# A change to a kernel

A Trainium2 kernel in raw Bass. Each change is traced through the code before it is run; then its result is given, and at the end why.

## The inputs

The reference program's inputs, by name, type and shape:

~~~text
x: float32 [1, 256, 256]
ctx_1024: float32 [1, 4096, 256]
mask_BxS2_bf1: bool [1, 4096]
L0_xattn_ln_x_g: float32 [256]
L0_xattn_ln_x_b: float32 [256]
L0_xattn_ln_l_g: float32 [256]
L0_xattn_ln_l_b: float32 [256]
L0_xattn_qn_g: float32 [64]
L0_xattn_kn_g: float32 [64]
L0_xattn_Wq: float32 [256, 1024]
L0_xattn_Wkv: float32 [256, 2048]
L0_xattn_Wout: float32 [1024, 256]
L0_xattn_bout: float32 [256]
L0_attn_Wq: float32 [256, 256]
L0_attn_bq: float32 [256]
L0_attn_Wk: float32 [256, 256]
L0_attn_bk: float32 [256]
L0_attn_Wv: float32 [256, 256]
L0_attn_bv: float32 [256]
L0_attn_Wo: float32 [256, 256]
L0_attn_bo: float32 [256]
L0_attn_Wfc: float32 [256, 256]
L0_attn_bfc: float32 [256]
L0_attn_proj: float32 [44, 16]
L0_ffn_Wg: float32 [256, 8]
L0_ffn_W1: float32 [8, 256, 1024]
L0_ffn_b1: float32 [8, 1024]
L0_ffn_W2: float32 [8, 1024, 256]
L0_ffn_b2: float32 [8, 256]
L0_ffn_Ws1: float32 [256, 1024]
L0_ffn_bs1: float32 [1024]
L0_ffn_Ws2: float32 [1024, 256]
L0_ffn_bs2: float32 [256]
~~~

## The kernel

This version passes the check below. Parts that the changes do not touch are left out, as marked.

~~~python
from contextlib import ExitStack
import concourse.bass as bass
from concourse import mybir
ALU = mybir.AluOpType
ACT = mybir.ActivationFunctionType
AX_X = mybir.AxisListType.X
F32 = mybir.dt.float32
F32R = mybir.dt.float32r
U32 = mybir.dt.uint32
P = 128
D = 256
KD = D // P
NQ = 256
# ... lines 14 to 17 left out
H = 16
DH = 64
INNER = H * DH
NPASS = H // 4
NU = NT // 2
STEPS = NPASS * NT
# ... lines 24 to 36 left out
FT = F // P
# ... lines 38 to 40 left out
class Turn:
    def __init__(self, c, per, i=None, ring=None):
        self.c, self.per, self.i, self.ring = c, per, i, ring or per
    def __add__(self, k):
        return Turn(self.c + k, self.per, self.i, self.ring)
    @property
    def n(self):
        return self.c if self.i is None else self.i * self.per + self.c
    @property
    def slot(self):
        return self.c % self.ring
    @property
    def lap(self):
        c = self.c // self.ring
        return c if self.i is None else self.i * (self.per // self.ring) + c
def run(eng, body, first, end, per):
    turns = (end - first) // per
    if turns > 1:
        with eng.Fori(0, turns) as i:
            for c in range(per):
                body(Turn(first + c, per, i))
        first += turns * per
    for c in range(first, end):
        body(Turn(c, per))
class PerformerWeights:
    def __init__(self, hold, sem):
        self.w = {name: hold(name, [P, KD, D]) for name in ("Wq", "Wk", "Wv", "Wo", "Wfc")}
# ... lines 68 to 75 left out
class ExpertWeights:
    def __init__(self, keep, sem):
        self.keep = keep
        self.w1_raw, self.w2_raw = [keep("w1_raw0", [P, KD, F])], [keep("w2_raw0", [P, FT, D])]
        self.b1 = keep("b1", [P, E + 1, FT])
        self.w1_in, self.w2_in = [sem(f"w1_in{b}") for b in range(2)], [sem(f"w2_in{b}") for b in range(2)]
        self.b1_in, self.numbered = sem("b1_in"), sem("numbered")
        self.w1_hi, self.w1_lo, self.w2_hi, self.w2_lo = sem("w1_hi"), sem("w1_lo"), sem("w2_hi"), sem("w2_lo")
    def rest(self, stay):
        self.w1_raw.append(stay("w1_raw1", [P, KD, F]))
# ... lines 86 to 90 left out
def wkv_view(a):
    return a["L0_xattn_Wkv"].rearrange("(k p) (s g n) -> g s p k n", p=P, s=2, g=NPASS)
def wq_view(a):
    return a["L0_xattn_Wq"].rearrange("(k p) (t n) -> t p k n", p=P, t=NPASS)
def perceiver_kernel(nc, a, out):
    with ExitStack() as outer:
        def sem(name):
            return outer.enter_context(nc.semaphore(name))
        def keep(name, shape, dt=F32):
            return outer.enter_context(nc.sbuf_tensor(name, shape, dt))
        x_res = keep("x_res", [P, QT, D])
        ident = keep("ident", [P, P])
        ones = keep("ones", [P, P])
# ... lines 104 to 114 stand in the diff
        last = nc.tensor.matmul(out, stationary(k, s), moving(k, m), start=n == 0, stop=n == len(terms) - 1)
    return last
# ... lines 117 to 123 stand in the diff
            return [ctx.enter_context(nc.sbuf_tensor(f"{name}{b}", shape, dt)) for b in range(n)]
        xn = ring(1, "xn", [P, NT, KD, 2, P], F32R)[0]
# ... lines 126 to 132 stand in the diff
        stats, mean_var = ring(2, "stats", [P, 2, 6]), ring(2, "mean_var", [P, 2, 2])
        var_eps, rstd, mean_off = ring(2, "var_eps", [P, 2]), ring(2, "rstd", [P, 2]), ring(2, "mean_off", [P, 1])
        z = ring(2, "z", [P, 2, D])
        affine = ring(2, "affine", [P, KD, 2, P])
        wq_raw = ring(1, "wq_raw", [P, KD, D])[0]
        wq = ring(1, "wq", [P, KD, 2, D], F32R)[0]
        q_sq, qn = ring(1, "q_sq", [P, 2 * 4, DH])[0], ring(1, "qn", [P, QT, 2, P])[0]
        q_ss, q_rms = ring(1, "q_ss", [P, 2 * 4])[0], ring(1, "q_rms", [P, 2 * 4])[0]
        q_parts = ring(2, "q_parts", [P, 2, 2, NQ], F32R)
        w_raw = ring(1, "w_raw", [P, KD, 2 * D])[0]
        w_quad = ring(2, "w_quad", [P, KD, 2, 2 * D], F32R)
        k_sq = ring(2, "k_sq", [P, 2, 2, DH])
        k_ss = ring(2, "k_ss", [P, 2, 2])
        k_rms = ring(2, "k_rms", [P, 2, 2])
        kn = ring(3, "kn", [P, 2, 2, DH])
        kt = ring(4, "kt", [P, 2, 2 * P], F32R)
        v = ring(6, "v", [P, 2, 2, DH])
        probs = ring(4, "probs", [P, 2, 2, NQ])
        probs_sum = ring(2, "probs_sum", [P, 2, 2, NQ])
        heads_out, inverse = [affine[b][:].rearrange("p k i n -> p k (i n)") for b in range(2)]
        inverse_q = ring(1, "inverse_q", [P, 2, QT, 2])[0]
        wout = ring(1, "wout", [P, 2, D])[0]
        bout = ring(1, "bout", [P, D])[0]
        kv_ps = [ctx.enter_context(nc.psum_tensor(f"kv_ps{b}", [P, 2, D], F32)) for b in range(2)]
        s_ps = [[ctx.enter_context(nc.psum_tensor(f"s_ps{h}{c}", [P, 2, NQ], F32)) for c in range(2)] for h in range(2)]
        o_ps = [ctx.enter_context(nc.psum_tensor(f"o_ps{b}", [P, 2, NQ], F32)) for b in range(2)]
# ... lines 159 to 161 left out
        ident_zeroed, const_done, ident_done, own = sem("ident_zeroed"), sem("const_done"), sem("ident_done"), sem("a_own")
# ... lines 163 to 172 left out
        wout_in, bout_in, bout_added = sem("wout_in"), sem("bout_in"), sem("bout_added")
        raw_done = sem("raw_done")
        kv_done, sq_done, ss_done, rms_done = sem("kv_done"), sem("sq_done"), sem("ss_done"), sem("rms_done")
        v_kept, kn_done, kt_done, kt_hi, kt_lo = sem("v_kept"), sem("kn_done"), sem("kt_done"), sem("kt_hi"), sem("kt_lo")
# ... lines 177 to 183 stand in the diff
                plan.append((1, (u - ahead) // 2))
            plan.append((0, u))
        taken = sum(g for g, _ in plan)
        plan += [(1, u) for u in range(taken, NU)] + [(g, u) for g in range(2, NPASS) for u in range(NU)]
# ... lines 188 to 224 left out
        def source(u):
            return x_res[:] if u == 0 else rows[(u + 1) // 2 % 3][:, (u + 1) % 2 * 2:(u + 1) % 2 * 2 + 2, :]
        def zt_ps(u, k):
            return (o_ps[1] if u <= 3 else s_ps[1][0])[:, k, :]
        def q_ps(t, i):
            return o_ps[t % 2][:, i, :]
        def totals_ps(g):
            return o_ps[g % 2]
        def y_ps(g):
            return o_ps[g % 2]
# ... lines 235 to 241 stand in the diff
            elif n < STEPS - 4:
                bank = s_ps[n % 4 // 2][n % 2]
            else:
                bank = (kv_ps[0], kv_ps[1], o_ps[0], o_ps[0])[n % 4]
# ... lines 246 to 258 left out
        @block.sync
        def _(sp):
# ... lines 261 to 266 left out
            def load_wout(g):
                sp.dma_start(wout[:], a["L0_xattn_Wout"][g * D:(g + 1) * D, :].rearrange("(j p) n -> p j n", p=P)).then_inc(wout_in, 16)
            def load_queries(t):
                sp.dma_start(wq_raw[:], wq_view(a)[t]).then_inc(wq_in, 16)
            sp.dma_start(x_res[:], a["x"].rearrange("o (j p) d -> p (o j) d", p=P)).then_inc(x_in, 16)
# ... lines 272 to 292 left out
            for name, tile in fw.w.items():
                sp.dma_start(tile[:], a["L0_attn_" + name].rearrange("(k p) n -> p k n", p=P)).then_inc(fw.w_in, 16)
            with nc.allow_non_contiguous_dma(reason="a vector onto partitions"):
                for name, tile in fw.columns.items():
                    sp.dma_start(tile[:], a["L0_attn_" + name].rearrange("(k p) -> p k", p=P)).then_inc(fw.bias_in, 16)
            for name, tile in fw.spread.items():
                sp.dma_start(tile[:], a["L0_attn_" + name].partition_broadcast(P)).then_inc(fw.bias_in, 16)
            sp.dma_start(ew.w1_raw[0][:], a["ffn_W1"][0].rearrange("(k p) f -> p k f", p=P)).then_inc(ew.w1_in[0], 16)
            sp.dma_start(ew.w2_raw[0][:], a["ffn_W2"][0].rearrange("(t p) n -> p t n", p=P)).then_inc(ew.w2_in[0], 16)
            sp.dma_start(ew.b1[:], a["ffn_b1"]).then_inc(ew.b1_in, 16)
            sp.wait_ge(fw.blocks_zeroed, 1)
            for h in range(H // KD):
                sp.dma_start(fw.proj_bd[DHP * h:DHP * (h + 1), h, :], a["L0_attn_proj"]).then_inc(fw.proj_in, 16)
            for g in range(2, NPASS):
# ... lines 307 to 310 left out
                sp.wait_ge(y_done, g - 1)
                load_wout(g - 1)
            sp.wait_ge(y_done, NPASS - 1)
            load_wout(NPASS - 1)
        @block.tensor
        def _(pe):
            def project(n):
# ... lines 318 to 329 left out
                part_products(nc, kv_ps[b][:].rearrange("p s n -> p (s n)"), lambda k, s: xn[:, t, k, s, :],
                              lambda k, s: w_quad[g % 2][:, k, s, :]).then_inc(kv_done, 1)
            def transpose_z(u):
# ... lines 333 to 338 left out
                for k in range(KD):
                    for i in range(2):
                        last = nc.tensor.transpose(zt_ps(u, k)[:, i * P:(i + 1) * P], z[u % 2][:, i, k * P:(k + 1) * P], ident[:])
                last.then_inc(zt_done, 1)
            def project_q(t):
# ... lines 344 to 347 left out
                else:
                    pe.wait_ge(y_added, t - 1)
# ... lines 350 to 353 left out
            def transpose_q(t):
                pe.wait_ge(qn_done, t + 1)
                for i in range(2):
                    for j in range(QT):
                        last = nc.tensor.transpose(q_ps(t, i)[:, j * P:(j + 1) * P], qn[:, j, i, :], ident[:])
                last.then_inc(qt_done, 1)
            def transpose_k(n):
# ... lines 361 to 368 left out
                for j in range(2):
                    last = nc.tensor.transpose(kt_ps(n)[:, j * P:(j + 1) * P], kn_at(n)[:, j].rearrange("p c d -> p (c d)"), ident[:])
                last.then_inc(kt_done, 1)
            def scores(n):
# ... lines 373 to 383 left out
                for j in range(2):
                    for term, (s, m) in enumerate(((0, 0), (0, 1), (1, 0))):
                        for c in range(2):
                            half = slice(c * DH, (c + 1) * DH)
                            last = nc.tensor.matmul(s_ps[b][c][:, j, :], kt_at(n)[half, s, j * P:(j + 1) * P],
# ... lines 389 to 391 left out
            def weight_v(n):
# ... lines 393 to 396 left out
                for j in range(2):
                    for c in range(2):
                        last = nc.tensor.matmul(o_ps[g % 2][c * DH:(c + 1) * DH, j, :], v_at(n)[:, j, c, :],
                                                probs_at(n)[:, j, c, :], start=t == 0 and j == 0,
                                                stop=t == NT - 1 and j == 1, skip_group_check=True)
                last.then_inc(pv_done, 1)
            def totals(g):
                pe.wait_ge(sum_done, 2 * (last_step(g) + 1))
                pe.wait_ge(kept_done, g + 1)
                for j in range(2):
                    for c in range(2):
                        last = nc.tensor.matmul(totals_ps(g)[c * DH:(c + 1) * DH, j, :], ones[:, 0:DH], probs_sum[g % 2][:, j, c, :],
                                                start=True, stop=True)
                last.then_inc(totals_done, 1)
            def project_out(g):
                pe.wait_ge(wout_in, 16 * (g + 1))
                pe.wait_ge(out_kept, 4 * (g + 1))
                for j in range(2):
                    for i in range(QT):
                        last = nc.tensor.matmul(y_ps(g)[:, i, :], heads_out[:, j, i * P:(i + 1) * P], wout[:, j, :],
                                                start=i == 0 and j == 0, stop=j == 1, skip_group_check=True)
                last.then_inc(y_done, 1)
            def last_heads():
                g = NPASS - 1
# ... lines 421 to 423 left out
                pe.wait_ge(wout_in, 16 * NPASS)
                for j in range(2):
                    for i in range(QT):
                        for c in range(2):
                            last = nc.tensor.matmul(totals_q(j)[:, i, c:c + 1], probs_sum[g % 2][:, j, c, i * P:(i + 1) * P], ones[:, 0:1],
                                                    start=True, stop=True, skip_group_check=True)
# ... lines 430 to 440 stand in the diff
            keep_busy(nc, s_ps[1][1][:, 0, 0:P], ident[:], ident[:], 12)
            project_q(0)
            transpose_z(1)
            project(0)
# ... lines 445 to 500 left out
            weight_v(e - 1)
            scores(e + 2)
            scores(e + 3)
            for n in range(e, e + 4):
# ... lines 505 to 511 stand in the diff
            for s in range(2):
                act.dma_start(w_raw[:, :, s * D:(s + 1) * D], wkv_view(a)[0, s]).then_inc(w_in, 16)
            with nc.allow_non_contiguous_dma(reason="a vector onto partitions"):
                for n, name in enumerate(("ln_x_g", "ln_x_b")):
# ... lines 516 to 518 left out
            nc.scalar.activation(unread[:], neg_half[:, 0:1], ACT.Exp)
# ... lines 520 to 545 left out
            def square_q(t):
                act.wait_ge(q_done, t + 1)
                nc.scalar.activation(q_sq[:].rearrange("p h d -> p (h d)"), o_ps[t % 2][:].rearrange("p i q -> p (i q)"), ACT.Square,
                                     scale=DH ** -0.5).then_inc(q_sq_done, 1)
            def keep_qt(t):
                act.wait_ge(qt_done, t + 1)
                nc.scalar.activation(q_parts[t % 2][:, :, 0, :], o_ps[t % 2][:], ACT.Copy, scale=gqk_col[:]).then_inc(qt_hi, 1)
            def square(n):
# ... lines 554 to 556 left out
                nc.scalar.activation(k_sq[n % 2][:].rearrange("p j c d -> p (j c d)"), kv_ps[n % 2][:, 0, :], ACT.Square,
                                     scale=DH ** -0.5).then_inc(sq_done, 1)
            def keep_raw(n):
                if kn_prior[n] is not None:
                    act.wait_ge(kt_done, kn_prior[n] + 1)
                nc.scalar.activation(kn_at(n).rearrange("p j c d -> p (j c d)"), kv_ps[n % 2][:, 0, :], ACT.Copy).then_inc(raw_done, 1)
            def keep_v(n):
# ... lines 564 to 567 left out
                nc.scalar.activation(v_at(n).rearrange("p j c d -> p (j c d)"), kv_ps[n % 2][:, 1, :],
# ... lines 569 to 578 left out
            def weights(n):
# ... lines 580 to 582 left out
                for c in range(2):
                    act.wait_ge(s_done, 2 * n + 1 + c)
                    nc.scalar.activation(probs_at(n)[:, :, c, :], s_ps[n % 2][c][:], ACT.Exp, bias=minus_bound[:]).then_inc(exp_done, 1)
            def keep_sums(g):
                act.wait_ge(pv_done, last_step(g) + 1)
                if g:
                    act.wait_ge(y_done, g)
                if g < NPASS - 1:
                    nc.scalar.activation(heads_out, o_ps[g % 2][:], ACT.Copy).then_inc(kept_done, 1)
                else:
                    for j in range(2):
                        nc.scalar.activation(heads_out[:, j, :], o_ps[g % 2][:, j, :], ACT.Copy).then_inc(kept_done, 1)
# ... lines 595 to 693 left out
        def _(dve):
            count = [0]
            def link(ins):
                count[0] += 1
                ins.then_inc(own, 1)
                dve.wait_ge(own, count[0])
# ... lines 700 to 725 left out
            def center(u):
# ... lines 727 to 729 left out
                nc.vector.tensor_scalar(z[b][:, 1, :], source(u)[:, 1, :], mean_var[b][:, 1, 0:1], rstd[b][:, 1:2],
                                        ALU.subtract, ALU.mult).then_inc(z_second, 1)
            def rest(u):
                dve.wait_ge(xn_hi, u + 1)
                tiles = xn[:, 2 * u:2 * u + 2].rearrange("p i k s n -> p k i s n")
                nc.vector.tensor_tensor(tiles[:, :, :, 1, :], affine[u % 2][:], tiles[:, :, :, 0, :].bitcast(F32), ALU.subtract).then_inc(xn_lo, 1)
            def queries_lo(t):
                dve.wait_ge(wq_hi, t + 1)
                nc.vector.tensor_tensor(wq[:, :, 1, :], wq_raw[:], wq[:, :, 0, :].bitcast(F32), ALU.subtract).then_inc(wq_lo, 1)
            def weights_lo(g, k):
                dve.wait_ge(w_hi, g + 1)
                nc.vector.tensor_tensor(w_quad[g % 2][:, k, 1, :], w_raw[:, k, :], w_quad[g % 2][:, k, 0, :].bitcast(F32),
                                        ALU.subtract).then_inc(w_lo, 1)
# ... lines 743 to 745 left out
            def scale_q(t):
                dve.wait_ge(q_rms_done, t + 1)
                nc.vector.scalar_tensor_tensor(qn[:].rearrange("p j i (c d) -> p (j i c) d", d=DH),
                                               q_rms[:].unsqueeze(2).to_broadcast([P, 2 * 4, DH]), 1.0 / RMS_FLOOR,
                                               o_ps[t % 2][:].rearrange("p j (h d) -> p (j h) d", d=DH), ALU.min, ALU.mult).then_inc(qn_done, 1)
            def qt_rest(t):
                dve.wait_ge(qt_hi, t + 1)
                nc.vector.scalar_tensor_tensor(q_parts[t % 2][:, :, 1, :], o_ps[t % 2][:], gqk_col[:], q_parts[t % 2][:, :, 0, :].bitcast(F32),
                                               ALU.mult, ALU.subtract).then_inc(qt_lo, 1)
            def scale_k(n):
# ... lines 756 to 759 left out
                else:
# ... lines 761 to 763 left out
                    k_rows = kv_ps[n % 2][:, 0, :].rearrange("p (j c d) -> p j c d", j=2, d=DH)
# ... lines 765 to 783 left out
            def kt_rest(n):
                dve.wait_ge(kt_hi, n + 1)
                nc.vector.tensor_tensor(kt_at(n)[:, 1, :], kt_ps(n), kt_at(n)[:, 0, :].bitcast(F32), ALU.subtract).then_inc(kt_lo, 1)
            def normalise(g, part):
# ... lines 788 to 793 left out
                nc.vector.tensor_tensor(heads_out[:, j, half], heads_out[:, j, half], inverse[:, j, half], ALU.mult).then_inc(out_kept, 1)
            def add_out(g):
                dve.wait_ge(y_done, g + 1)
                if g:
                    dve.wait_ge(y_added, g)
                nc.vector.tensor_tensor(x_res[:], x_res[:], y_ps(g)[:], ALU.add).then_inc(y_added, 1)
            def add_heads():
                added = NPASS - 1
                dve.wait_ge(y_added, added)
                for j in range(2):
# ... lines 804 to 818 stand in the diff
            dve.wait_ge(w_in, 32)
            nc.vector.tensor_copy(w_quad[0][:, :, 0, :], w_raw[:]).then_inc(w_hi, 1)
            queries_lo(0)
            statistics(1)
# ... lines 823 to 907 left out
            for e in range(FIRST, STEPS - 4, 4):
# ... lines 909 to 931 left out
                if e == FIRST:
                    dve.wait_ge(bout_in, 16)
                    nc.vector.tensor_tensor(x_res[:], x_res[:], bout[:].unsqueeze(1).to_broadcast([P, QT, D]), ALU.add).then_inc(bout_added, 1)
# ... lines 935 to 958 left out
        @block.gpsimd
        def _(pool):
            def root(n):
# ... lines 962 to 964 left out
                nc.gpsimd.tensor_tensor(k_rms[n % 2][:].rearrange("p i c -> p (i c)"), k_ss[n % 2][:].rearrange("p i c -> p (i c)"),
                                        neg_half[:, 0:4], ALU.pow).then_inc(rms_done, 1)
            def root_of(u):
# ... lines 968 to 976 left out
                nc.gpsimd.tensor_tensor(rstd[u % 2][:], var_eps[u % 2][:], neg_half[:, 0:2], ALU.pow).then_inc(root_done, 1)
            def root_q(t):
                pool.wait_ge(q_ss_done, t + 1)
                nc.gpsimd.tensor_tensor(q_rms[:], q_ss[:], neg_half[:, 0:8], ALU.pow).then_inc(q_rms_done, 1)
            nc.gpsimd.memset(neg_half[:], -0.5).then_inc(const_done, 1)
            nc.gpsimd.memset(ident[:], 0.0).then_inc(ident_zeroed, 1)
            pool.wait_ge(ident_zeroed, 1)
            nc.gpsimd.affine_select(out=ident[:], in_=ident[:], compare_op=ALU.not_equal, fill=1.0,
# ... lines 985 to 988 left out
            nc.gpsimd.memset(ones[:], 1.0).then_inc(const_done, 1)
# ... lines 990 to 997 left out
            nc.gpsimd.memset(fw.proj_bd[:], 0.0).then_inc(fw.blocks_zeroed, 1)
            nc.gpsimd.memset(fw.diag_bd[:], 0.5 * DHP ** -0.5).then_inc(fw.blocks_started, 1)
            nc.gpsimd.memset(fw.pair_mask[:], 1.0).then_inc(fw.blocks_started, 1)
            for m in range(FIRST // 2):
# ... lines 1002 to 1009 left out
                if m == 10:
                    pool.wait_ge(fw.blocks_started, 2)
                    for k, (tile, pattern, rows_of) in enumerate(((fw.diag_bd, [[-DHP, H // KD]], DHP), (fw.pair_mask, [[-M, 2], [0, VW]], M))):
                        nc.gpsimd.affine_select(out=tile[:], in_=tile[:], compare_op=ALU.is_ge, fill=0.0, base=0,
                                                pattern=pattern, channel_multiplier=1).then_inc(fw.blocks_half, 1)
                        pool.wait_ge(fw.blocks_half, 1 + k)
                        nc.gpsimd.affine_select(out=tile[:], in_=tile[:], compare_op=ALU.is_ge, fill=0.0, base=rows_of - 1,
                                                pattern=[[-s, c] for s, c in pattern], channel_multiplier=-1).then_inc(fw.blocks_done, 1)
# ... lines 1018 to 1026 left out
def row_norm(nc, dve, own, eps_done, root_done, src, dst, stats, mean_var, var_eps, rstd):
    for j in range(QT):
        last = nc.vector.bn_stats(stats[:, j, :], src[:, j, :])
    last.then_inc(own, 1)
    dve.wait_ge(own, 1)
    for j in range(QT):
        last = nc.vector.bn_aggr(mean_var[:, j, :], stats[:, j, :])
    last.then_inc(own, 1)
    dve.wait_ge(own, 2)
    nc.vector.tensor_scalar_add(var_eps[:], mean_var[:, :, 1], LN_EPS).then_inc(eps_done, 1)
    dve.wait_ge(root_done, 1)
    for j in range(QT):
# ... lines 1039 to 1045 stand in the diff
    with ExitStack() as ctx:
        def sb(name, shape, dt=F32):
            return ctx.enter_context(nc.sbuf_tensor("f_" + name, shape, dt))
        w, columns, spread = fw.w, fw.columns, fw.spread
        stats, mean_var, var_eps, rstd = sb("stats", [P, QT, 6]), sb("mean_var", [P, QT, 2]), sb("var_eps", [P, QT]), sb("rstd", [P, QT])
        z, zt = sb("z", [P, QT, D]), sb("zt", [P, KD, NQ])
        proj_bd, diag_bd, pair_mask = fw.proj_bd, fw.diag_bd, fw.pair_mask
# ... lines 1053 to 1065 left out
        ps = ctx.enter_context(nc.psum_tensor("f_ps", [P, 8, 512], F32))
        own, eps_done, root_done, z_done, zt_done, zt_kept = (
# ... lines 1068 to 1072 left out
        key_tops, key_top, key_top_all = sem("f_key_tops"), sem("f_key_top"), sem("f_key_top_all")
        k_less, q_less, k_shifted, q_shifted = sem("f_k_less"), sem("f_q_less"), sem("f_k_shifted"), sem("f_q_shifted")
        k_feats, q_feats = sem("f_k_feats"), sem("f_q_feats")
        context_done, qp_done, context_kept, qp_kept = (
# ... lines 1077 to 1083 stand in the diff
            return ps[:, 2 * j:2 * j + 2, 360:360 + P]
        def bank(n, j, half):
            return (4 if n == QUERY else 0) + 2 * j + half
        def exponents(n, j):
# ... lines 1088 to 1091 left out
        def diagonal(n):
            b = bank(n, 0, 0)
            return ps[:, b:b + 4, EW:EW + HH]
        def head_rows(g):
# ... lines 1096 to 1101 stand in the diff
        def _(pool):
            pool.wait_ge(eps_done, 1)
            nc.gpsimd.tensor_tensor(rstd[:], var_eps[:], neg_half[:, 0:QT], ALU.pow).then_inc(root_done, 1)
            pool.wait_ge(ew.w1_hi, 1)
            pool.wait_ge(zt_kept, 1)
            pool.wait_ge(proj_split, 1)
            nc.gpsimd.tensor_tensor(ew.w1_first[:, :, 1, :], ew.w1_raw[0][:], ew.w1_first[:, :, 0, :].bitcast(F32),
                                    ALU.subtract).then_inc(ew.w1_lo, 1)
            pool.wait_ge(key_top, 1)
            nc.gpsimd.partition_all_reduce(top_key[:, 1, :], top_key[:, 0, :], P, bass.bass_isa.ReduceOp.max).then_inc(key_top_all, 1)
            nc.gpsimd.iota(ew.number[:], [[1, E]], base=0, channel_multiplier=0).then_inc(ew.numbered, 1)
        @block.tensor
        def _(pe):
            def busy(bank, count):
                keep_busy(nc, ps[:, bank, 0:D], ident[:], w["Wq"][:, 0, :], count)
# ... lines 1117 to 1122 left out
            def exponents_of(n, parts_done, done):
                for j in range(QT):
                    for half in range(KD):
                        if j == 0:
                            pe.wait_ge(parts_done, half + 1)
                        b = ps[:, bank(n, j, half)]
                        part_products(nc, b[:, 0:EW], lambda k, s: qk_t[:, n, half, s, j * P:(j + 1) * P],
                                      lambda k, s: proj_p[:, s, :], 1)
                        last = nc.tensor.matmul(b[:, EW:EW + HH], qk_sq[:, n, half, j * P:(j + 1) * P],
# ... lines 1132 to 1138 stand in the diff
                    last = nc.tensor.transpose(ps[:, k, j * P:(j + 1) * P], z[:, j, k * P:(k + 1) * P], ident[:])
            last.then_inc(zt_done, 1)
            busy(7, 2)
            pe.wait_ge(zt_kept, 1)
            transposed(KEY, "Wk", k_done)
            transposed(QUERY, "Wq", q_done)
            pe.wait_ge(proj_split, 1)
            pe.wait_ge(fw.blocks_done, 2)
# ... lines 1147 to 1157 left out
            busy(5, 2)
            for j in range(QT):
                pe.wait_ge(q_shifted, 2)
                pe.wait_ge(q_feats, j + 1)
                for g in range(NPAIR):
                    at = g * NQ + j * P
                    last = nc.tensor.transpose(ps[0:PAIR, 4 + at // 512, at % 512:at % 512 + P],
                                               feats[:, QUERY, j, g * PAIR:(g + 1) * PAIR], ident[:])
# ... lines 1166 to 1168 left out
            for j in range(QT):
                nc.tensor.matmul(ps[0:PAIR, 0, 0:NPAIR * 2 * VW], feat_eps[:], v_one[:, j].rearrange("p h d -> p (h d)"),
                                 start=j == 0, stop=False, skip_group_check=True)
            for j in range(QT):
                pe.wait_ge(k_feats, j + 1)
                for g in range(NPAIR):
                    last = nc.tensor.matmul(ps[0:PAIR, 0, g * 2 * VW:(g + 1) * 2 * VW], feats[:, KEY, j, g * PAIR:(g + 1) * PAIR],
                                            v_one[:, j, 2 * g:2 * g + 2, :].rearrange("p h d -> p (h d)"),
                                            start=False, stop=j == QT - 1, skip_group_check=True)
            last.then_inc(context_done, 1)
            busy(1, 1)
            pe.wait_ge(qp_kept, 1)
            pe.wait_ge(context_kept, 1)
            for half in range(KD):
                for g in range(4 * half, 4 * half + 4):
                    last = nc.tensor.matmul(ps[head_rows(g), 1 + half, 0:NQ], k_ctx[:, g].rearrange("f c d -> f (c d)"),
                                            qp_t[:, g * NQ:(g + 1) * NQ], start=True, stop=True, skip_group_check=True,
# ... lines 1186 to 1188 left out
            for half in range(KD):
                for g in range(4 * half, 4 * half + 4):
                    last = nc.tensor.matmul(ps[head_rows(g), 3 + half, 0:NQ], kv_ctx[:, g].rearrange("f c d -> f (c d)"),
                                            qp_t[:, g * NQ:(g + 1) * NQ], start=True, stop=True, skip_group_check=True,
                                            tile_position=(0, 32 * (g % 4)))
                last.then_inc(o_done, 1)
            for j in range(QT):
                nc.tensor.matmul(fc_ps(j), ones[0:1, :], spread["bfc"][0:1, :], start=True, stop=False)
            for k in range(KD):
# ... lines 1198 to 1203 left out
                if k == 0:
                    busy(3, 2)
            for k in range(KD):
                pe.wait_ge(ht_kept, k + 1)
                for j in range(QT):
                    last = nc.tensor.matmul(fc_ps(j), h_t[:, k, j * P:(j + 1) * P], w["Wfc"][:, k, :],
# ... lines 1210 to 1218 stand in the diff
            nc.scalar.activation(ew.w2_first[:, :, 0, :], ew.w2_raw[0][:], ACT.Copy).then_inc(ew.w2_hi, 1)
            act.wait_ge(fw.bias_in, 16 * 5)
            def parts(n, name, done, kept):
                for half in range(KD):
# ... lines 1223 to 1234 left out
            act.wait_ge(ew.w1_in[1], 16)
            nc.scalar.activation(ew.w1_second[:, :, 0, :], ew.w1_raw[1][:], ACT.Copy).then_inc(ew.w1_hi, 1)
# ... lines 1237 to 1240 left out
        @block.vector
        def _(dve):
            flat = proj_bd[:].rearrange("p h m -> p (h m)")
            for j in range(QT):
                last = nc.vector.bn_stats(stats[:, j, :], x_res[:, j, :])
            last.then_inc(own, 1)
            dve.wait_ge(own, 1)
            for j in range(QT):
                last = nc.vector.bn_aggr(mean_var[:, j, :], stats[:, j, :])
            last.then_inc(own, 1)
            dve.wait_ge(own, 2)
            nc.vector.tensor_scalar_add(var_eps[:], mean_var[:, :, 1], LN_EPS).then_inc(eps_done, 1)
            dve.wait_ge(fw.proj_in, 16 * HH)
# ... lines 1254 to 1256 left out
            for j in range(QT):
                last = nc.vector.tensor_scalar(z[:, j, :], x_res[:, j, :], mean_var[:, j, 0:1], rstd[:, j:j + 1], ALU.subtract, ALU.mult)
# ... lines 1259 to 1264 left out
            nc.vector.tensor_tensor(proj_p[:, 1, :], flat, proj_p[:, 0, :].bitcast(F32), ALU.subtract).then_inc(proj_split, 1)
            nc.vector.memset(v_one[:], 1.0).then_inc(ones_set, 1)
            dve.wait_ge(fw.bias_in, 16 * 5)
            def lo_parts(n, name, kept, done):
                for half in range(KD):
                    dve.wait_ge(kept, half + 1)
                    nc.vector.scalar_tensor_tensor(qk_t[:, n, half, 1, :], qt_ps(n, half), columns[name][:, half:half + 1],
                                                   qk_t[:, n, half, 0, :].bitcast(F32), ALU.add, ALU.subtract).then_inc(done, 1)
            def shift(n, j, done):
                nc.vector.tensor_tensor(feats[:, n, j].rearrange("p (k h m) -> p k h m", k=KD, m=M), exponents(n, j),
                                        less[:, n, 2 * j:2 * j + 2].unsqueeze(3).to_broadcast([P, KD, HH, M]), ALU.subtract).then_inc(done, 1)
# ... lines 1276 to 1286 left out
            last.then_inc(own, 1)
            dve.wait_ge(own, 3)
# ... lines 1289 to 1309 left out
            dve.wait_ge(fw.blocks_done, 2)
# ... lines 1311 to 1321 left out
            dve.wait_ge(ew.w1_hi, 2)
            dve.wait_ge(ew.w1_lo, 1)
            nc.vector.tensor_tensor(ew.w1_second[:, :, 1, :], ew.w1_raw[1][:], ew.w1_second[:, :, 0, :].bitcast(F32),
                                    ALU.subtract).then_inc(ew.w1_lo, 1)
# ... lines 1326 to 1334 stand in the diff
    FH = FT // 2
    with ExitStack() as ctx:
        def sb(name, shape, dt=F32):
            return ctx.enter_context(nc.sbuf_tensor("e_" + name, shape, dt))
        def pair(name, shape, dt=F32):
            return [sb(f"{name}{b}", shape, dt) for b in range(2)]
        w1_raw, w2_raw = ew.w1_raw, ew.w2_raw
        b1 = pair("b1_now", [P, FT])
        w1 = [ew.w1_first, ew.w1_second]
        w2 = [ew.w2_first, sb("w2_second", [P, FT, 2, D], F32R)]
        b2 = sb("b2", [E1, D])
# ... lines 1346 to 1356 left out
        share = sb("share", [P, QT, E1])
        share_t = sb("share_t", [E1, NQ])
        act_f = sb("act_f", [P, FT, NQ])
        act_p = sb("act_p", [P, 2, FT, NQ], F32R)
        h_ps = ctx.enter_context(nc.psum_tensor("e_h_ps", [P, FT, NQ], F32))
        y_ps = [ctx.enter_context(nc.psum_tensor(f"e_y_ps{b}", [P, QT, D], F32)) for b in range(2)]
        gate_ps = ctx.enter_context(nc.psum_tensor("e_gate_ps", [P, 512], F32))
        bias_ps = ctx.enter_context(nc.psum_tensor("e_bias_ps", [P, QT, D], F32))
        w1_in, w2_in, w1_hi, w1_lo, w2_hi, w2_lo = ew.w1_in, ew.w2_in, ew.w1_hi, ew.w1_lo, ew.w2_hi, ew.w2_lo
        b1_kept, b2_in, wg_in = sem("e_b1_kept"), sem("e_b2_in"), sem("e_wg_in")
        own, eps_done, root_done, z_done, zt_done, zt_kept = (
            sem("e_own"), sem("e_eps_done"), sem("e_root_done"), sem("e_z_done"), sem("e_zt_done"), sem("e_zt_kept"))
        zp_hi, zp_done, logits_done, neg_done, gate_exp_done = (
            sem("e_zp_hi"), sem("e_zp_done"), sem("e_logits_done"), sem("e_neg_done"), sem("e_gate_exp_done"))
        share_done, share_t_done, share_t_kept, bias_done = (
            sem("e_share_done"), sem("e_share_t_done"), sem("e_share_t_kept"), sem("e_bias_done"))
# ... lines 1373 to 1383 stand in the diff
                e = bass.ds(t.n, 1)
                sp.wait_ge(w1_lo, t.n - 1)
                sp.dma_start(w1_raw[t.slot][:], a["ffn_W1"][e].rearrange("e (k p) f -> p (e k) f", p=P)).then_inc(w1_in[t.slot], 16)
                sp.wait_ge(w2_lo, t.n - 1)
                sp.dma_start(w2_raw[t.slot][:], a["ffn_W2"][e].rearrange("e (t p) n -> p (e t) n", p=P)).then_inc(w2_in[t.slot], 16)
            run(sp, load, 2, E1, 2)
            rows_out = out.rearrange("o (j p) d -> j p (o d)", p=P)
            for j in range(QT):
                sp.wait_ge(row_added, j + 1)
                sp.dma_start(rows_out[j], x_res[:, j, :]).then_inc(stored, 16)
            sp.wait_ge(stored, 16 * QT)
        @block.gpsimd
        def _(pool):
            pool.wait_ge(eps_done, 1)
            nc.gpsimd.tensor_tensor(rstd[:], var_eps[:], neg_half[:, 0:QT], ALU.pow).then_inc(root_done, 1)
            def lo1(t):
                pool.wait_ge(w1_hi, t.n + 1)
                nc.gpsimd.tensor_tensor(w1[t.slot][:, :, 1, :], w1_raw[t.slot][:], w1[t.slot][:, :, 0, :].bitcast(F32),
                                        ALU.subtract).then_inc(w1_lo, 1)
                biases(t)
            def biases(t):
                nc.gpsimd.tensor_copy(b1[t.slot][:], ew.b1[:, bass.ds(t.n, 1), :].rearrange("p e f -> p (e f)")).then_inc(b1_kept, 1)
            pool.wait_ge(ew.b1_in, 16)
# ... lines 1407 to 1422 stand in the diff
                for k in range(KD):
                    last = nc.tensor.matmul(gate_ps[:, j * E:(j + 1) * E], zt[:, k, j * P:(j + 1) * P], wg[:, k, :],
                                            start=k == 0, stop=k == KD - 1)
            last.then_inc(logits_done, 1)
            pe.wait_ge(zp_done, 1)
            def up(t):
                pe.wait_ge(w1_lo, t.n + 1)
                for b in range(BANKS):
                    if t.c >= 1:
                        pe.wait_ge(silu_done, t.n * BANKS + (b + 1 - BANKS))
                    for f in range(b * FB, (b + 1) * FB):
                        last = part_products(nc, h_ps[:, f, :], lambda k, s: w1[t.slot][:, k, s, f * P:(f + 1) * P],
                                             lambda k, s: zp[:, k, s, :])
                    last.then_inc(up_done, 1)
            def down(t):
# ... lines 1438 to 1441 left out
                for half in range(2):
                    pe.wait_ge(act_lo, t.n * 2 + (1 + half))
                    terms = [(f, s, m) for f in range(half * FH, (half + 1) * FH) for s, m in ((0, 0), (0, 1), (1, 0))]
                    for j in range(QT):
                        for n, (f, s, m) in enumerate(terms):
                            last = nc.tensor.matmul(y_ps[b][:, j, :], act_p[:, s, f, j * P:(j + 1) * P], w2[b][:, f, m, :],
                                                    start=half == 0 and j == 0 and n == 0,
                                                    stop=half == 1 and n == len(terms) - 1, skip_group_check=True)
                    last.then_inc(down_done, 1)
            def last_down(t):
# ... lines 1452 to 1454 left out
                for half in range(2):
                    pe.wait_ge(act_lo, t.n * 2 + (1 + half))
# ... lines 1457 to 1467 left out
            up(Turn(0, 2))
            up(Turn(1, 2))
            pe.wait_ge(share_done, 1)
            for j in range(QT):
                last = nc.tensor.transpose(bias_ps[0:E1, j, 0:P], share[:, j, :], ident[:])
            last.then_inc(share_t_done, 1)
            down(Turn(0, 2))
# ... lines 1475 to 1479 left out
            run(pe, turn, 2, E1, 2)
            last_down(Turn(E1 - 1, 2))
        @block.scalar
        def _(act):
            def hi1(t):
# ... lines 1485 to 1487 left out
                nc.scalar.activation(w1[t.slot][:, :, 0, :], w1_raw[t.slot][:], ACT.Copy).then_inc(w1_hi, 1)
# ... lines 1489 to 1493 left out
            def silu(t):
                act.wait_ge(b1_kept, t.n + 1)
                for b in range(BANKS):
                    act.wait_ge(up_done, t.n * BANKS + (b + 1))
                    if t.c >= 1 and b % (BANKS // 2) == 0:
                        act.wait_ge(act_lo, t.n * 2 + (b // (BANKS // 2) - 1))
                    for f in range(b * FB, (b + 1) * FB):
                        last = nc.scalar.activation(act_f[:, f, :], h_ps[:, f, :], ACT.Silu, bias=b1[t.slot][:, f:f + 1])
# ... lines 1502 to 1515 left out
            silu(Turn(0, 2))
            hi2(Turn(1, 2))
            run(act, turn, 1, E1 - 1, 2)
            silu(Turn(E1 - 1, 2))
        @block.vector
        def _(dve):
            row_norm(nc, dve, own, eps_done, root_done, x_res, z, stats, mean_var, var_eps, rstd).then_inc(z_done, 1)
            count = [NORM_LINKS]
            def link(ins):
                count[0] += 1
                ins.then_inc(own, 1)
                dve.wait_ge(own, count[0])
            def lo2(t):
                dve.wait_ge(w2_hi, t.n + 1)
                nc.vector.tensor_tensor(w2[t.slot][:, :, 1, :], w2_raw[t.slot][:], w2[t.slot][:, :, 0, :].bitcast(F32), ALU.subtract).then_inc(w2_lo, 1)
            def split_act(t):
                for half in range(2):
# ... lines 1533 to 1538 left out
                    nc.vector.tensor_tensor(act_p[:, 1, tiles], act_f[:, tiles], act_p[:, 0, tiles].bitcast(F32), ALU.subtract).then_inc(act_lo, 1)
            def add(t):
# ... lines 1541 to 1543 left out
                for j in range(QT):
                    last = nc.vector.scalar_tensor_tensor(x_res[:, j, :], y_ps[t.slot][:, j, :], share[:, j, bass.ds(t.n, 1)],
                                                          x_res[:, j, :], ALU.mult, ALU.add)
# ... lines 1547 to 1558 left out
            nc.vector.tensor_tensor(zp[:, :, 1, :], zt[:], zp[:, :, 0, :].bitcast(F32), ALU.subtract).then_inc(zp_done, 1)
# ... lines 1560 to 1563 left out
            dve.wait_ge(ew.numbered, 1)
            link(nc.vector.tensor_copy(number_f[:], ew.number[:]))
# ... lines 1566 to 1579 left out
                    link(nc.vector.tensor_scalar(picked[:, j, c, :], number_f[:], best_f[:, j, c:c + 1],
                                                 two[:, j, 2 + c:3 + c], ALU.is_equal, ALU.mult))
                last = nc.vector.tensor_tensor(share[:, j, 0:E], picked[:, j, 0, :], picked[:, j, 1, :], ALU.add)
            last.then_inc(share_done, 1)
            lo2(Turn(0, 2))
# ... lines 1585 to 1590 stand in the diff
            link(nc.vector.tensor_tensor(x_res[:], x_res[:], bias_ps[:], ALU.add))
            add(Turn(0, 2))
            lo2(Turn(2, 2))
            run(dve, turn, 2, E1 - 1, 2)
            split_act(Turn(E1 - 1, 2))
            add(Turn(E1 - 2, 2))
            dve.wait_ge(added, E1 - 1)
            for j in range(QT):
                if j == 0:
                    dve.wait_ge(first_rows, 1)
                else:
                    dve.wait_ge(down_done, 2 * E1)
                nc.vector.scalar_tensor_tensor(x_res[:, j, :], last_ps(j), share[:, j, E1 - 1:E1],
                                               x_res[:, j, :], ALU.mult, ALU.add).then_inc(row_added, 1)
# ... lines 1605 to 1616 left out
def laid_out(np, inputs):
    arrays = {name: np.ascontiguousarray(x) for name, x in inputs.items()}
    arrays["mask_BxS2_bf1"] = np.ascontiguousarray(arrays["mask_BxS2_bf1"].reshape(CT, P).T)
    for name in ("Wq", "Wk", "Wv", "Wo", "Wfc", "proj"):
        arrays["L0_attn_" + name] = np.ascontiguousarray(arrays["L0_attn_" + name].T)
    for name in ("W1", "b1", "W2", "b2"):
        own, shared = arrays.pop("L0_ffn_" + name), arrays.pop(f"L0_ffn_{name[0]}s{name[1]}")
        arrays["ffn_" + name] = np.concatenate([own, shared[None]])
    arrays["ffn_b1"] = np.ascontiguousarray(arrays["ffn_b1"].reshape(E + 1, FT, P).transpose(2, 0, 1))
    return arrays
~~~

## The check

Each version is built for the chip and then run in the instruction-level simulator with its race detector on. The run must end, and the outputs must be finite and agree with the reference within bounds. A version can fail by a data race, a semaphore race, a deadlock, NaN or inf, wrong values, a read of memory that it has not written, or a refusal by the build. The simulator fills memory that was never written with NaN and refuses most reads of bytes that still belong to an earlier tile.

## Change 1, to the kernel above

~~~diff
--- before.py
+++ after.py
@@ -104,11 +104,13 @@
         neg_half = keep("neg_half", [P, QT * H])
         fw = PerformerWeights(lambda name, shape, dt=F32: keep("f_" + name, shape, dt), sem)
         ew = ExpertWeights(keep, sem)
-        attention(nc, sem, a, x_res, ident, ones, neg_half, fw, ew)
+        block = outer.enter_context(nc.Block())
+        attended, performed = sem("attended"), sem("performed")
+        attention(nc, sem, block, a, x_res, ident, ones, neg_half, fw, ew, attended)
         with ExitStack() as scope:
             ew.rest(lambda name, shape, dt=F32: scope.enter_context(nc.sbuf_tensor(name, shape, dt)))
-            performer(nc, sem, a, x_res, ident, ones, neg_half, fw, ew)
-            experts(nc, sem, a, x_res, out, ident, neg_half, ew)
+            performer(nc, sem, block, a, x_res, ident, ones, neg_half, fw, ew, attended, performed)
+            experts(nc, sem, block, a, x_res, out, ident, neg_half, fw, ew, performed)
 def part_products(nc, out, stationary, moving, kd=KD):
     terms = [(k, s, m) for k in range(kd) for s, m in ((0, 0), (0, 1), (1, 0))]
     for n, (k, s, m) in enumerate(terms):
@@ -117,7 +119,7 @@
 def keep_busy(nc, out, stationary, moving, count):
     for _ in range(count):
         nc.tensor.matmul(out, stationary, moving, start=True, stop=True, skip_group_check=True)
-def attention(nc, sem, a, x_res, ident, ones, neg_half, fw, ew):
+def attention(nc, sem, block, a, x_res, ident, ones, neg_half, fw, ew, attended):
     FIRST = 2 * NU + 2
     with ExitStack() as ctx:
         def ring(n, name, shape, dt=F32):
@@ -126,7 +128,7 @@
         tile_mask, mask_raw = ring(1, "tile_mask", [P, NT])[0], ring(1, "mask_raw", [P, CT], mybir.dt.uint8)[0]
         minus_bound, bound = ring(1, "minus_bound", [P, 1])[0], ring(1, "bound", [P, DH + 2])[0]
         gains = ring(1, "gains", [P, 2, 2, KD])[0]
-        unread = ring(1, "unread", [P, 1])[0]
+        unread, ended = ring(1, "unread", [P, 1])[0], ring(1, "ended", [P, 1])[0]
         gq, gqk = ring(1, "gq", [P, 2, DH])[0], ring(1, "gqk", [P, DH])[0]
         gq_col, gqk_col = ring(1, "gq_col", [P, 2])[0], ring(1, "gqk_col", [P, 1])[0]
         rows = ring(3, "rows", [P, GT, D])
@@ -177,7 +179,6 @@
         s_done, exp_done, sum_done, pv_done = sem("s_done"), sem("exp_done"), sem("sum_done"), sem("pv_done")
         kept_done, totals_done, inverse_done, out_kept, y_done, y_added = (
             sem("kept_done"), sem("totals_done"), sem("inverse_done"), sem("out_kept"), sem("y_done"), sem("y_added"))
-        block = ctx.enter_context(nc.Block())
         ahead, plan = 17, []
         for u in range(NU):
             if u >= ahead and (u - ahead) % 2 == 0:
@@ -235,7 +236,7 @@
         def totals_q(j):
             return kv_ps[j][:].rearrange("p s n -> p (s n)")[:, 0:QT * 2].rearrange("p (i c) -> p i c", i=QT)
         def head_ps(j, c, i):
-            return s_ps[j][c][:, i, :]
+            return (s_ps[i][c] if j == 0 else o_ps[c] if i == 0 else s_ps[0][c])[:, 0, :]
         def kt_ps(n):
             if n < FIRST:
                 bank = s_ps[0][n % 2]
@@ -430,11 +431,14 @@
                     last.then_inc(totals_done, 1)
                     pe.wait_ge(kept_done, NPASS + j)
                     for i in range(QT):
+                        if j:
+                            pe.wait_ge(kept_done, NPASS + 1)
+                        if j and i:
+                            pe.wait_ge(y_added, NPASS - 1 + 3)
                         for c in range(2):
                             half = slice(c * DH, (c + 1) * DH)
-                            last = nc.tensor.matmul(head_ps(j, c, i), heads_out[half, j, i * P:(i + 1) * P], wout[half, j, :],
-                                                    start=True, stop=True, skip_group_check=True)
-                    last.then_inc(y_done, 1)
+                            nc.tensor.matmul(head_ps(j, c, i), heads_out[half, j, i * P:(i + 1) * P], wout[half, j, :],
+                                             start=True, stop=True, skip_group_check=True).then_inc(y_done, 1)
             pe.wait_ge(ident_done, 1)
             keep_busy(nc, s_ps[1][1][:, 0, 0:P], ident[:], ident[:], 14)
             transpose_z(0)
@@ -505,7 +509,7 @@
                 weight_v(n)
             last_heads()
             pe.wait_ge(fw.w_in, 16 * len(fw.w))
-            keep_busy(nc, o_ps[0][:, 0, :], ident[:], fw.w["Wq"][:, 0, :], 4)
+            keep_busy(nc, kv_ps[0][:, 0, :], ident[:], fw.w["Wq"][:, 0, :], 2)
         @block.scalar
         def _(act):
             act.dma_start(wq_raw[:], wq_view(a)[0]).then_inc(wq_in, 16)
@@ -804,15 +808,16 @@
                     dve.wait_ge(totals_done, NPASS + j)
                     nc.vector.reciprocal(inverse_q[:, j], totals_q(j)).then_inc(inverse_done, 1)
                     dve.wait_ge(inverse_done, 4 * (NPASS - 1) + j + 1)
-                    dve.wait_ge(y_done, NPASS + j)
                     for c in range(2):
                         for i in range(QT):
+                            dve.wait_ge(y_done, NPASS - 1 + 4 * j + 2 * i + c + 1)
                             if j or c:
                                 dve.wait_ge(y_added, added - 1)
                             nc.vector.scalar_tensor_tensor(x_res[:, i, :], head_ps(j, c, i), inverse_q[:, j, i, c:c + 1], x_res[:, i, :],
                                                            ALU.mult, ALU.add).then_inc(y_added, 1)
                             added += 1
                 dve.wait_ge(y_added, added)
+                nc.vector.memset(ended[:], 0.0).then_inc(attended, 1)
             statistics(0)
             offset(0)
             center(0)
@@ -1039,7 +1044,7 @@
         last = nc.vector.tensor_scalar(dst[:, j, :], src[:, j, :], mean_var[:, j, 0:1], rstd[:, j:j + 1],
                                        ALU.subtract, ALU.mult)
     return last
-def performer(nc, sem, a, x_res, ident, ones, neg_half, fw, ew):
+def performer(nc, sem, block, a, x_res, ident, ones, neg_half, fw, ew, attended, performed):
     HH = H // KD
     EW = HH * M
     QUERY, KEY = 0, 1
@@ -1077,7 +1082,6 @@
             sem("f_context_done"), sem("f_qp_done"), sem("f_context_kept"), sem("f_qp_kept"))
         sums_done, o_done, inverse_done, ot_kept = sem("f_sums_done"), sem("f_o_done"), sem("f_inverse_done"), sem("f_ot_kept")
         ht_done, ht_kept, fc_done = sem("f_ht_done"), sem("f_ht_kept"), sem("f_fc_done")
-        block = ctx.enter_context(nc.Block())
         def qt_ps(n, half):
             return ps[:, (6 if n == QUERY else 4) + half, 0:NQ]
         def v_ps(j):
@@ -1096,6 +1100,7 @@
             return slice(32 * (g % 4), 32 * (g % 4 + 1))
         @block.sync
         def _(sp):
+            sp.wait_ge(attended, 1)
             sp.dma_start(ew.w1_raw[1][:], a["ffn_W1"][1].rearrange("(k p) f -> p k f", p=P)).then_inc(ew.w1_in[1], 16)
             sp.dma_start(ew.w2_raw[1][:], a["ffn_W2"][1].rearrange("(t p) n -> p t n", p=P)).then_inc(ew.w2_in[1], 16)
         @block.gpsimd
@@ -1132,7 +1137,7 @@
                                                 diag_bd[:], start=True, stop=True)
                     last.then_inc(done, 1)
             pe.wait_ge(fw.w_in, 16 * len(w))
-            busy(7, 6)
+            busy(0, 5)
             pe.wait_ge(z_done, 1)
             for k in range(KD):
                 for j in range(QT):
@@ -1210,9 +1215,9 @@
                                             start=False, stop=k == KD - 1)
                     if k == KD - 1:
                         last.then_inc(fc_done, 1)
-            busy(3, 1)
         @block.scalar
         def _(act):
+            act.wait_ge(attended, 1)
             act.wait_ge(ew.w1_in[0], 16)
             nc.scalar.activation(ew.w1_first[:, :, 0, :], ew.w1_raw[0][:], ACT.Copy).then_inc(ew.w1_hi, 1)
             act.wait_ge(ew.w2_in[0], 16)
@@ -1326,9 +1331,9 @@
             for j in range(QT):
                 dve.wait_ge(fc_done, j + 1)
                 last = nc.vector.scalar_tensor_tensor(x_res[:, j, :], fc_ps(j), 0.0, x_res[:, j, :], ALU.max, ALU.add)
-            last.then_inc(own, 1)
-            dve.wait_ge(own, 4)
-def experts(nc, sem, a, x_res, out, ident, neg_half, ew):
+            last.then_inc(performed, 1)
+            dve.wait_ge(performed, 1)
+def experts(nc, sem, block, a, x_res, out, ident, neg_half, fw, ew, performed):
     E1 = E + 1
     BANKS = FT * NQ // 512
     FB = FT // BANKS
@@ -1373,11 +1378,11 @@
         up_done, silu_done, act_hi, act_lo, down_done, added = (
             sem("e_up_done"), sem("e_silu_done"), sem("e_act_hi"), sem("e_act_lo"), sem("e_down_done"), sem("e_added"))
         first_rows, row_added, stored = sem("e_first_rows"), sem("e_row_added"), sem("e_stored")
-        block = ctx.enter_context(nc.Block())
         def last_ps(j):
             return y_ps[(E1 - 1) % 2][:, 0, :] if j == 0 else bias_ps[:, 1, :]
         @block.sync
         def _(sp):
+            sp.wait_ge(performed, 1)
             sp.dma_start(wg[:], a["L0_ffn_Wg"].rearrange("(k p) e -> p k e", p=P)).then_inc(wg_in, 16)
             sp.dma_start(b2[:], a["ffn_b2"]).then_inc(b2_in, 16)
             def load(t):
@@ -1406,17 +1411,18 @@
             pool.wait_ge(ew.b1_in, 16)
             biases(Turn(0, 2))
             biases(Turn(1, 2))
-            pool.wait_ge(act_lo, 2)
-            run(pool, lo1, 2, E1, 2)
+            biases(Turn(2, 2))
+            pool.wait_ge(act_lo, 4)
+            run(pool, lo1, 3, E1, 2)
         @block.tensor
         def _(pe):
-            keep_busy(nc, h_ps[:, 0, :], ident[:], x_res[:, 0, :], 7)
+            keep_busy(nc, h_ps[:, 4, :], ident[:], fw.w["Wq"][:, 0, :], 7)
             pe.wait_ge(z_done, 1)
             for k in range(KD):
                 for j in range(QT):
                     last = nc.tensor.transpose(y_ps[k][:, 0, j * P:(j + 1) * P], z[:, j, k * P:(k + 1) * P], ident[:])
                 last.then_inc(zt_done, 1)
-            keep_busy(nc, h_ps[:, 0, :], ident[:], x_res[:, 0, :], 2)
+            keep_busy(nc, h_ps[:, 4, :], ident[:], fw.w["Wq"][:, 0, :], 2)
             pe.wait_ge(zt_kept, KD)
             pe.wait_ge(wg_in, 16)
             for j in range(QT):
@@ -1585,6 +1591,8 @@
             split_act(Turn(0, 2))
             dve.wait_ge(share_t_done, 1)
             nc.vector.tensor_copy(share_t[:].rearrange("e (j n) -> e j n", j=QT), bias_ps[0:E1, :, 0:P]).then_inc(share_t_kept, 1)
+            dve.wait_ge(w1_hi, 3)
+            nc.vector.tensor_tensor(w1[0][:, :, 1, :], w1_raw[0][:], w1[0][:, :, 0, :].bitcast(F32), ALU.subtract).then_inc(w1_lo, 1)
             lo2(Turn(1, 2))
             split_act(Turn(1, 2))
             dve.wait_ge(bias_done, 1)
~~~

### Trace

1. Hunks in order.
- Top level: one `nc.Block()` for all three phases; new semaphores `attended`, `performed`.
- `attention`: signature; new tile `ended`; own block removed.
- `head_ps(j, c, i)`: now `s_ps[i][c]`, `o_ps[c]` or `s_ps[0][c]`, always `[:, 0, :]`.
- `last_heads`: new waits on `kept_done` and `y_added`; `y_done` raised by every matmul.
- Tail `keep_busy`: `o_ps[0]` becomes `kv_ps[0][:, 0, :]`, count 2.
- `add_heads`: `y_done` wait per term; memset of `ended` raises `attended`.
- `performer`: block removed; SP and ACT wait on `attended`; `busy(7, 6)` becomes `busy(0, 5)`; `busy(3, 1)` dropped; last `own` link becomes `performed`.
- `experts`: block removed; SP waits on `performed`; Pool does `biases(2)`, waits `act_lo >= 4`, starts `lo1` at 3; fillers go to `h_ps[:, 4, :]` reading `fw.w["Wq"]`; DVE takes the low part of `w1[0]` for expert 2.

2. `y_done` counts. NPASS = 16 // 4 = 4; QT = 2 from the shapes. `project_out` for g = 0..2 leaves `y_done` at 3. PE order is j, i, c, so matmul (j, i, c) brings it to 3 + 4j + 2i + c + 1: 4 for (0,0,0), 7 for (0,1,1), 11 for (1,1,1). The DVE wait `NPASS - 1 + 4 * j + 2 * i + c + 1` is the same formula. The Trainium skill, TensorE: Matmul & The Clock Gate, states that matmuls start and end in program order, so each count names one matmul.

3. Banks of `head_ps`. j=0: (i,c) goes to `s_ps[0][0]`, `s_ps[0][1]`, `s_ps[1][0]`, `s_ps[1][1]`. j=1, i=0: `o_ps[0]`, `o_ps[1]`. j=1, i=1: `s_ps[0][0]`, `s_ps[0][1]` again. Each tensor is 2×256×4 = 2048 bytes, one bank, and the two row halves c write different banks.
- Is `s_ps[0][c]` overwritten before DVE reads it? DVE order is c, i. `y_added` starts at 3: (c0,i0) gives 4, (c0,i1) 5, (c1,i0) 6, (c1,i1) 7. The reads of `s_ps[0][0]` and `s_ps[0][1]` are 4 and 6. `pe.wait_ge(y_added, NPASS - 1 + 3)` is 6 and closes it.
- Is `o_ps[1]` (g = 3) overwritten before ACT copies it? `kept_done` is 3 after g = 0..2, then 4 and 5. `pe.wait_ge(kept_done, NPASS + 1)` is 5, both copies.
- `o_ps[0]` is the bank of `kt_ps` for the last steps, read before the scores that PE has already issued; the waits of `scores` are left out.
- Deadlock? `y_added` 6 needs `y_done` 4, 6 and 5, all from j=0, which PE issues before that wait. No cycle.

4. Tail filler on `kv_ps[0]`. `totals_q(j)` is `kv_ps[j]` columns 0:4, read by `nc.vector.reciprocal(inverse_q[:, j], totals_q(j))`. The filler writes columns 0:256 of `kv_ps[0]`. PE has waited on `y_added >= 6`; those adds follow `dve.wait_ge(inverse_done, 13)`, the completion of the j=0 reciprocal. The write comes after the read. `kv_ps[1]` is untouched here.

5. `attended`. The memset follows `dve.wait_ge(y_added, added)` with added = 11, so all PE head matmuls and all adds are complete. SP and ACT wait on it. Pool enters on `eps_done`, which DVE raises later. DVE's `bn_stats` on `x_res` follows the same `y_added` wait. `ended` is only written.

6. PE entering `performer`. It waits only on `fw.w_in`, already met, then runs `busy(0, 5)` into `ps[:, 0, 0:D]`. `f_ps` is [P, 8, 512] fp32, all eight banks, over the eight attention tensors. `kv_ps[0]` is allocated first; if allocation runs in order it is bank 0, which step 4 shows free. The printed lines do not give the addresses. Under that order no DVE read collides: the j=1 reciprocal reads bank 1 and the adds read banks 2, 3, 6 and 7. The transposes wait on `z_done`, raised by DVE after `attended`, which also covers `busy(7, 2)`.

7. Is a newly named tile read while it holds an earlier tile's bytes? `w["Wq"]` and `ident` are `keep` tiles, loaded under `fw.w_in` and `ident_done`. Fillers only write PSUM. `ew.w1_raw[1]` and `ew.w2_raw[1]` lie over attention's SBUF and are loaded after `sp.wait_ge(attended, 1)`. Attention's last SBUF readers are the head matmuls and adds, covered by step 5; the filler reads kept tiles only.

8. PE entering `experts`. The filler writes `h_ps[:, 4, :]`, byte offset 4×256×4 = 4096, bank 2 of `h_ps`, without a wait on `performed`. The line that sets F and `fc_ps` are left out. The index needs FT ≥ 5; five PSUM tensors fit eight banks if `h_ps` takes up to four, consistent with FT = 8. In `performer` bank 2 holds the sums `ps[head_rows(g), 1 + half]`, read before `ht_kept`, on which PE waits through `k = KD - 1`. The open point is whether DVE's `fc_ps(j)` read, gated by `fc_done`, sits in bank 2; that line is not printed. Switching the moving operand from `x_res` to `Wq` removes a read that would overlap DVE's final write of `x_res`. Shapes: stationary 128×128, moving 128×256, output 256 columns.

9. Other engines entering `experts`. SP waits on `performed` before writing `wg` and `b2`. DVE waits on `performed` before `row_norm` reads `x_res`; `own` is now the separate `e_own`. Pool's first line is `pool.wait_ge(eps_done, 1)` on `e_eps_done`, so `biases` writes `b1_now` after `performed`. ACT's first lines are partly left out; `silu(0)` waits on `b1_kept` and `up_done`.

10. `biases(Turn(2, 2))` has slot 2 % 2 = 0 and writes `b1[0]`. The diff places it before `pool.wait_ge(act_lo, 4)`, directly after `biases(0)` and `biases(1)`. Pool's sequence is: wait `b1_in`, copy expert 0 into `b1[0]` (`b1_kept` 1), copy expert 1 into `b1[1]` (2), copy expert 2 into `b1[0]` (3). Who reads `b1[0]`? `silu(0)`: `act.wait_ge(b1_kept, t.n + 1)` is 1, then `bias=b1[t.slot][:, f:f + 1]`. Before the change the third copy came inside `lo1(2)`, after `pool.wait_ge(act_lo, 2)`, which follows `split_act(0)` and so `silu(0)`. That wait is gone from in front of it. Nothing orders the third copy against ACT's reads of `b1[0]`, nor against the first copy beyond queue position. ACT waits on count 1 only, so it is not ordered after the third copy either. This is an unordered write and read of the same SBUF bytes on every schedule; in time, the copy lands long before `up_done`, so expert 0 would take expert 2's bias.

11. The moved low part. `dve.wait_ge(w1_hi, 3)` follows `hi1(2)`, whose waits are left out; it raises `w1_lo` to 3. `act_lo >= 4` comes from `split_act(1)`, later on DVE, and `lo1(3)` also needs `w1_hi >= 4`; a fourth increment alone cannot meet `w1_lo >= 3`, and `split_act(1)` is issued behind the DVE subtract. Operands are SBUF, as in the `w1_second` line. `up(2)` is issued after `down(0)`, whose `act_lo` 2 precedes the new line, so no cycle shows.

12. Weighing. The counts in steps 2 to 5 close. The bank overlaps in steps 6 and 8 depend on unprinted placement and are possible only. Step 10 is certain: `biases(Turn(2, 2))` rewrites `b1[0]` with no wait on `silu(0)`. The race detector should flag it at the third copy or at `silu(0)`'s first bias read, ahead of any value comparison. The forecast is a data race, with wrong values as the consequence if it went unflagged.

Verdict before the run: it fails with a data race (chance of passing: 3 in 100).

### Result

The version failed with a data race.

~~~text
RaceCondition: Single-core race (core 0)
WRITE(e_b1_now0) without proper synchronization with prior op WRITE(e_b1_now0) which is Pool instruction #198, but this WRITE is only synchronized with Pool instructions through #194.
Prior Instruction I-10319 :  PL TensorCopy wait:S[b1_in]>=16 out=[dt.float32@e_b1_now0_set:[[8, 128], [1, 8]]] in=[dt.float32@b1_set:[[72, 128], [1, 8]]]  update:S[e_b1_kept]++1
Current Instruction I-10321 :  PL TensorCopy out=[dt.float32@e_b1_now0_set:[[8, 128], [1, 8]]] in=[dt.float32@b1_set+16:[[72, 128], [1, 8]]]  update:S[e_b1_kept]++1
~~~

## Trying a fix

Step 10 found this fault. Pool #198, I-10321, reads `b1_set+16`, expert 2, and rewrites `e_b1_now0` after I-10319 with Pool synchronized only through #194. The third copy needs `act_lo >= 2` before it, which covers both the first copy and the bias reads of `silu(0)`.

~~~diff
--- before.py
+++ after.py
@@ -1412,4 +1412,5 @@
             biases(Turn(0, 2))
             biases(Turn(1, 2))
+            pool.wait_ge(act_lo, 2)
             biases(Turn(2, 2))
             pool.wait_ge(act_lo, 4)
~~~

`act_lo` reaches 2 only after `split_act(0)`, hence after `silu(0)`, which itself waited for the first copy. So both the write pair and the bias reads are ordered, as before the change. Neither `silu(0)` nor `silu(1)` needs a third `b1_kept`, so no cycle appears. The remaining risk is a hidden second fault, in the mixed `w1_lo` increments or the filler bank of step 8. Chance of passing: 85 in 100.

The patched version passed the check.

The run confirms that the added `pool.wait_ge(act_lo, 2)` removes the reported fault; the patched version was not run on a chip. "Pool #198, I-10321" is false: #198 is I-10319, the first copy. That `act_lo` 2 follows `silu(0)` rests partly on left-out waits in `split_act`. The patch cures the fault for the check and gives up only the early third copy; moving that copy below `pool.wait_ge(act_lo, 4)` would likely serve too.

## Why change 1 failed

The deciding rule is the check's and comes from the message: a second write by Pool of the same bytes must be synchronized with the first, and queue position on Pool does not count. In the kernel above, the copy for expert 2 came inside `lo1`, behind `pool.wait_ge(act_lo, 2)`. The change raised that wait to 4 and left it below the new copy, which also left the bias reads of `silu(Turn(0, 2))` unprotected.

On a chip. This kernel was not run on a chip.

The trace in hindsight. Step 10 decided it: the slot and the lost wait are right. It led with the write against the read in `silu(0)`. The message reports the write against the first copy, which step 10 gave one clause; no run shows the wrong bias for expert 0.

Step 6 says "the adds read banks 2, 3, 6 and 7". PE waits for `y_added` 6 only, so the add that brings it to 7 may still be reading `s_ps[1][1]`, bank 5 under that order; bank 0 stays free.

Step 11 says "a fourth increment alone cannot meet `w1_lo >= 3`". On top of the first two increments it would make the count 3. What holds it back is the wait of `lo1(3)` behind `act_lo >= 4`, which needs `split_act(1)`, issued on DVE behind the subtract.

Steps 6 and 8 guessed PSUM placement, and steps 3, 9, 10 and 11 rested in part on left-out waits. The message bears out FT = 8. The patched version keeps the lines that steps 3, 6, 8, 9 and 11 discuss, so the simulator's check does not object to them.

To carry over, for the check. When a write into a ring slot is pulled out of a loop body or moved above a wait, compute its slot and list that slot's previous writer and readers. Check that a wait covering them still stands in front of the write, also when the previous writer is on the same Pool queue.
